# A change to a kernel

A Trainium2 kernel in Tile. Each change is traced through the code before it is run; then its result is given, and at the end why.

## The inputs

From the reference program:

~~~python
kernel_name = 'mk_sandwich_d1_jaxref_r8_07be8e'
~~~

The reference program's inputs, by name, type and shape:

~~~text
L0_attn_hidden_states: float32 [8, 512, 128]
L0_attn_Wq: float32 [256, 128]
L0_attn_Wk: float32 [256, 128]
L0_attn_Wv: float32 [1024, 128]
L0_attn_Wo: float32 [128, 1024]
L0_attn_g_weight: float32 [64]
L0_ffn_Wqkv: float32 [6, 128, 3072]
L0_ffn_q_scale: float32 [6, 64]
L0_ffn_k_scale: float32 [6, 64]
L0_ffn_Wo: float32 [6, 1024, 128]
L0_ffn_ln_g: float32 [6, 128]
L0_ffn_ln_b: float32 [6, 128]
L0_ffn_W1: float32 [6, 128, 682]
L0_ffn_b1: float32 [6, 682]
L0_ffn_W2: float32 [6, 341, 128]
L0_ffn_b2: float32 [6, 128]
~~~

## The kernel

This version passes the check below.

~~~python
from contextlib import ExitStack
import concourse.bass as bass
import concourse.tile as tile
from concourse import mybir
from concourse._compat import with_exitstack
from concourse.masks import make_identity
F32 = mybir.dt.float32
BF16 = mybir.dt.bfloat16
AF = mybir.ActivationFunctionType
ALU = mybir.AluOpType
AX = mybir.AxisListType
PSUM = bass.MemoryType.PSUM
P = 128
DM = 128
H = 16
FD = 16
HD = 64
W = 32
NEG = -(2.0**100)
EPS = 1e-5
FILL = 16
IN_STEP = 98
@with_exitstack
def sandwich_kernel(ctx: ExitStack, tc: tile.TileContext, ins: dict, out: bass.AP):
    nc = tc.nc
    x_d = ins["L0_attn_hidden_states"]
    B, N, _ = x_d.shape
    NB = N // P
    assert B >= 2
    DEPTH = ins["L0_ffn_Wqkv"].shape[0]
    INNER = H * HD
    DI = ins["L0_ffn_W2"].shape[1]
    CH = [(c, min(P, DI - c)) for c in range(0, DI, P)]
    NCH = len(CH)
    const = ctx.enter_context(tc.tile_pool(name="const", bufs=1))
    ident = const.tile([P, P], F32, tag="ident", name="ident")
    make_identity(nc, ident)
    identb = const.tile([P, P], BF16, tag="identb", name="identb")
    nc.vector.tensor_copy(identb, ident)
    eps = const.tile([P, 1], F32, tag="eps", name="eps")
    nc.vector.memset(eps, EPS)
    dram = ctx.enter_context(tc.tile_pool(name="dram", bufs=1, space=bass.MemoryType.DRAM))
    x1 = [dram.tile([P, NB, DM], F32, tag=f"x1_{b}", name=f"x1_{b}") for b in range(B)]
    state = [const.tile([P, N + 1], F32, tag=f"state_{b}", name=f"state_{b}") for b in range(B)]
    for b in range(B):
        nc.vector.memset(state[b][HD:P, 0:1], 0.0)
    NV = 3 * DEPTH + 2 * NCH * DEPTH
    vec = const.tile([P, NV + 1], F32, tag="vec", name="vec")
    g_c, b_c, b2_c = (vec[:, i * DEPTH : (i + 1) * DEPTH] for i in range(3))
    b1_c = vec[:, 3 * DEPTH : NV].rearrange("p (c l) -> p c l", l=DEPTH)
    gw = vec[:, NV : NV + 1]
    mask = const.tile([P, 2 * W], BF16, tag="mask", name="mask")
    mask0 = const.tile([P, 2 * W], BF16, tag="mask0", name="mask0")
    each = const.tile([2 * W, P], BF16, tag="each", name="each")
    for a in range(2):
        for w in range(4):
            nc.vector.tensor_copy(
                each[W * a : W * (a + 1), W * w : W * (w + 1)], ident[W * a : W * (a + 1), W * a : W * (a + 1)]
            )
    def transposed(ps, src, rows, cols):
        nc.tensor.transpose(ps[:cols, :rows], src, ident[:rows, :rows])
    tables, exps, divisions, copies, pcopies, maxima = [], [], [], [], [], []
    def log_and_exp(behind):
        ld = nc.scalar.preload_act_table_set("natural_log_exp_and_others")
        if behind is not None:
            issue_behind(ld, behind)
        tables.append(ld)
    def gelu_only():
        ld = nc.scalar.preload_act_table_set("gelu_and_others")
        issue_behind(ld, pcopies[-1])
        issue_behind(ld, exps[-1])
        tables.append(ld)
    def issue_behind(later, earlier):
        tc.add_manual_dep(
            later.ins, earlier.ins.name,
            mybir.DependencyInfo(mybir.DependencyClass.NoSync, mybir.DependencyReason.DATA),
            reason="order on an engine",
        )
    def inverse_root(dst, src, bias=0.0):
        ln = nc.scalar.activation(dst, src, AF.Ln, bias=bias)
        issue_behind(ln, tables[-1])
        exps.append(nc.scalar.activation(dst, dst, AF.Exp, scale=-0.5))
    def layer_norm(pool, dst, src, nb, by_log=False, later=False):
        st = pool.tile([P, nb, 6], F32, tag="ln_st", name="ln_st")
        mv = pool.tile([P, nb, 2], F32, tag="ln_mv", name="ln_mv")
        rs = pool.tile([P, nb], F32, tag="ln_rs", name="ln_rs")
        for j in range(nb):
            nc.vector.bn_stats(st[:, j, :], src[:, j, :])
        for j in range(nb):
            nc.vector.bn_aggr(mv[:, j, :], st[:, j, :])
        if by_log:
            inverse_root(rs, mv[:, :, 1], eps)
        else:
            nc.vector.tensor_scalar(rs, mv[:, :, 1], EPS, None, ALU.add)
            nc.scalar.activation(rs, rs, AF.Sqrt)
            nc.vector.reciprocal(rs, rs)
        def last(behind=None):
            for j in range(nb):
                t = nc.vector.tensor_scalar(
                    dst[:, j, :], src[:, j, :], mv[:, j, 0:1], rs[:, j : j + 1], ALU.subtract, ALU.mult
                )
                if behind is not None:
                    issue_behind(t, behind)
        if later:
            return last
        last()
    psum = ctx.enter_context(tc.tile_pool(name="psum", bufs=2, space=PSUM))
    wl = ctx.enter_context(tc.tile_pool(name="wl", bufs=2))
    f2 = ctx.enter_context(tc.tile_pool(name="f2", bufs=2))
    f3 = ctx.enter_context(tc.tile_pool(name="f3", bufs=3))
    f1 = ctx.enter_context(tc.tile_pool(name="f1", bufs=1))
    HF = HD // 2
    NP = H // 2
    NQ = H // 4
    xin = {}
    def load_x(b):
        t = f2.tile([P, NP, W + P], F32, tag="kT", name=f"xin_{b}")
        xin[b] = t.rearrange("p a b -> p (a b)")[:, : NB * DM].rearrange("p (n d) -> p n d", d=DM)
        nc.sync.dma_start(xin[b], x_d[b].rearrange("(n p) d -> p n d", p=P))
    tw = wl.tile([P, 3, 2, 512], F32, tag="wqkv", name="tw")
    a_w = ins["attn_w"].rearrange("p (t s c) -> p t s c", t=3, s=2)
    nc.sync.dma_start(tw[:, 0], a_w[:, 0])
    load_x(0)
    nc.sync.dma_start(tw[:, 1], a_w[:, 1])
    nc.sync.dma_start(tw[:, 2], a_w[:, 2])
    nc.sync.dma_start(vec, ins["vectors"])
    wqk = tw[:, 0]
    wvT = tw[:, 1].rearrange("p s c -> p (s c)")
    woT = tw[:, 2].rearrange("p s (c d) -> p (s c) d", d=DM)
    keep = const.tile([P, P], F32, tag="keep", name="keep")
    nc.gpsimd.memset(keep, 1.0)
    nc.gpsimd.affine_select(
        out=keep, in_=keep, compare_op=ALU.is_ge, fill=0.0, base=0, pattern=[[1, P]], channel_multiplier=-1,
    )
    same = const.tile([P, P], F32, tag="same", name="same")
    nc.vector.memset(same, 0.0)
    for a in range(2):
        nc.vector.memset(same[HD * a : HD * (a + 1), HD * a : HD * (a + 1)], 1.0)
    eps4 = const.tile([P, 1], F32, tag="eps4", name="eps4")
    nc.vector.memset(eps4, 4.0 * EPS)
    t = f3.tile([P, 2, 512], F32, tag="v0", name="tri")
    tri = t.rearrange("p a b -> p (a b)")[:, : 2 * P].rearrange("p (a b) -> p a b", b=P)
    nc.gpsimd.memset(tri, 0.0)
    nc.gpsimd.affine_select(
        out=tri[:, 0, :], in_=tri[:, 0, :], compare_op=ALU.is_ge, fill=NEG,
        base=0, pattern=[[1, P]], channel_multiplier=-1,
    )
    nc.gpsimd.affine_select(
        out=tri[:, 1, :], in_=tri[:, 1, :], compare_op=ALU.is_ge, fill=NEG,
        base=0, pattern=[[-1, P]], channel_multiplier=1,
    )
    for qd in range(4):
        r = slice(qd * W, (qd + 1) * W)
        nc.vector.tensor_copy(mask[r].rearrange("p (s j) -> p s j", s=2), tri[r, :, r])
    nc.vector.tensor_copy(mask0, mask)
    nc.vector.memset(mask0[0:W, 0:W], NEG)
    NG = NQ * B
    bt = [dict() for _ in range(B)]
    gr = [dict() for _ in range(NG)]
    def norm_in(b):
        if b + 1 < B:
            load_x(b + 1)
        bt[b]["xl"] = xl = f1.tile([P, NB, DM], F32, tag="xn", name=f"xl_{b}")
        layer_norm(f2, xl, xin.pop(b), NB, by_log=True)
    def in_by_features(b):
        xl = bt[b].pop("xl")
        ps = psum.tile([P, NB, P], F32, tag="tr", name="tr")
        for j in range(NB):
            transposed(ps[:, j, :], xl[:, j, :], P, P)
        bt[b]["xlT"] = xlT = f2.tile([P, N], F32, tag="ge", name=f"xlT_{b}")
        nc.scalar.copy(xlT, ps.rearrange("p a b -> p (a b)"))
        cb = f2.tile([P, NB], F32, tag="cb", name=f"cb_{b}")
        nc.vector.memset(cb[:, 0:1], 0.0)
        nc.vector.tensor_reduce(cb[:, 1:NB], ps[:, : NB - 1, :], AX.X, ALU.add)
        for j in range(2, NB):
            nc.vector.tensor_tensor(cb[:, j : j + 1], cb[:, j : j + 1], cb[:, j - 1 : j], ALU.add)
        bt[b]["cb"] = cb
    def sums_before(b):
        ps = psum.tile([P, NP, NB], F32, tag="tr", name="vs")
        for c in range(NP):
            nc.tensor.matmul(ps[:, c, :], wvT[:, c * P : (c + 1) * P], bt[b]["cb"], start=True, stop=True)
        bt[b]["vs"] = vs = f2.tile([P, NP, NB], F32, tag="vs", name=f"vs_{b}")
        nc.vector.tensor_copy(vs, ps)
    def project_qk(G):
        b, g = divmod(G, NQ)
        gr[G]["qk"] = qk = f2.tile([P, 2, N], F32, tag="pe", name=f"tqk_{G}")
        for s in range(2):
            ps = psum.tile([P, N], F32, tag="tr", name="qk")
            nc.tensor.matmul(ps, wqk[:, s, g * P : (g + 1) * P], bt[b]["xlT"], start=True, stop=True)
            nc.scalar.copy(qk[:, s], ps)
    def project_v(G):
        b, g = divmod(G, NQ)
        gr[G]["v"] = v = f3.tile([P, NB, 4 * HD], F32, tag="v0", name=f"tv_{G}")
        for j0 in range(0, NB, 2):
            ps = psum.tile([P, 2, 4 * HD], F32, tag="tr", name="vv")
            for j in range(2):
                nc.tensor.matmul(
                    ps[:, j], bt[b]["xlT"][:, (j0 + j) * P : (j0 + j + 1) * P],
                    wvT[:, g * 4 * HD : (g + 1) * 4 * HD], start=True, stop=True,
                )
            nc.vector.tensor_copy(v[:, j0 : j0 + 2], ps)
    STEPS = [[0], [1], [2, 3]]
    steps = [(G, s) for G in range(NG) for s in range(len(STEPS))]
    def squares(k):
        G, s = steps[k]
        qk = gr[G]["qk"]
        sc = [psum.tile([P, 2, N], F32, tag="mm", name="sc") for _ in range(2)]
        at_, places = 0, []
        for m in STEPS[s]:
            n = N - m * P
            for h in range(4):
                r = slice(32 * h, 32 * h + 32)
                nc.tensor.matmul(
                    sc[h // 2][:, h % 2, at_ : at_ + n],
                    qk[r, 1, m * P : (m + 1) * P], qk[r, 0, m * P :], start=True, stop=True,
                    skip_group_check=True,
                )
            places.append((m, at_, n))
            at_ += n
        am = f2.tile([P, 4, 512], F32, tag=("qk", "v2")[k % 2], name="am")
        for i in range(2):
            nc.scalar.activation(
                am[:, 2 * i : 2 * i + 2, :at_], sc[i][:, :, :at_], AF.Square, bias=1.0, scale=0.25
            )
        for m, o, n in places:
            nc.vector.scalar_tensor_tensor(
                am[:, :, o : o + P], am[:, :, o : o + P], 1.0,
                keep.unsqueeze(1).to_broadcast([P, 4, P]), ALU.add, ALU.mult,
            )
        gr[G]["am", s] = am, places
    def weigh(k):
        G, s = steps[k]
        b, g = divmod(G, NQ)
        if s == 0:
            gr[G]["y"] = psum.tile([P, 2, N], F32, tag="s", name="y", bufs=1)
        y, v = gr[G]["y"], gr[G]["v"]
        am, places = gr[G].pop(("am", s))
        for m, o, n in places:
            for h in range(4):
                r = slice(HD * (h % 2), HD * (h % 2 + 1))
                nc.tensor.matmul(
                    y[r, h // 2, m * P :], v[:, m, h * HD : (h + 1) * HD], am[:, h, o : o + n],
                    start=(m == 0), stop=(m == NB - 1), skip_group_check=True,
                )
        if s == len(STEPS) - 1:
            yT = f2.tile([P, 2, NB, P], F32, tag="sq", name="yT")
            with tc.high_priority():
                for i in range(2):
                    nc.vector.tensor_tensor(
                        yT[:, i], y[:, i].rearrange("p (n m) -> p n m", m=P),
                        bt[b]["vs"][:, 2 * g + i, :].unsqueeze(2).to_broadcast([P, NB, P]), ALU.add,
                    )
            ysq = f2.tile([P, 2, N], F32, tag="t1", name="ysq")
            nc.scalar.activation(ysq, yT.rearrange("p a n m -> p a (n m)"), AF.Square)
            gr[G]["yT"], gr[G]["ysq"] = yT, ysq
    def head_norm(G):
        yT, ysq = gr[G].pop("yT"), gr[G].pop("ysq")
        rs = f2.tile([P, 2, N], F32, tag="t2", name="rs")
        for i in range(2):
            ps = psum.tile([P, N], F32, tag="tr", name="ms")
            nc.tensor.matmul(ps, same, ysq[:, i], start=True, stop=True)
            ln = nc.scalar.activation(rs[:, i], ps, AF.Ln, bias=eps4, scale=1.0 / HD)
            issue_behind(ln, tables[-1])
        exps.append(nc.scalar.activation(rs, rs, AF.Exp, scale=-0.5))
        gr[G]["yn"] = yn = f1.tile([P, 2, N], F32, tag=("qT", "pT", "on", "oT")[G % NQ], name="yn")
        nc.vector.scalar_tensor_tensor(
            yn.rearrange("p a n -> p (a n)"), yT.rearrange("p a n m -> p (a n m)"), gw,
            rs.rearrange("p a n -> p (a n)"), ALU.mult, ALU.mult,
        )
    def attn_out(b):
        po = psum.tile([P, NB, DM], F32, tag="tr", name="po")
        for nb in range(NB):
            for c in range(NP):
                nc.tensor.matmul(
                    po[:, nb, :], gr[NQ * b + c // 2]["yn"][:, c % 2, nb * P : (nb + 1) * P], woT[:, c, :],
                    start=(c == 0), stop=(c == NP - 1),
                )
        xr = f1.tile([P, NB, DM], F32, tag="xr", name="xr")
        nc.sync.dma_start(xr, x_d[b].rearrange("(n p) d -> p n d", p=P))
        t = f1.tile([P, NCH, N], F32, tag="gT", name="ao")
        ao = t[:, 0].rearrange("p (n d) -> p n d", d=DM)
        layer_norm(f2, ao, po, NB, by_log=True)
        nc.gpsimd.tensor_tensor(xr, xr, ao, ALU.add)
        nc.sync.dma_start(x1[b], xr)
        t = f1.tile([P, N], F32, tag="xnT", name="xs")
        bt[b]["xs"] = xs = t.rearrange("p (n d) -> p n d", d=DM)
        layer_norm(f2, xs, xr, NB, by_log=True)
    def to_state(b):
        xs = bt[b].pop("xs")
        ps = psum.tile([P, NB, P], F32, tag="tr", name="tr")
        for j in range(NB):
            transposed(ps[:, j, :], xs[:, j, :], P, P)
        pf = ps.rearrange("p a b -> p (a b)")
        for a in range(2):
            r = slice(HD * a, HD * (a + 1))
            nc.vector.tensor_copy(state[b][r, a : N + a], pf[r])
    def slot(k):
        G, ph = divmod(k, len(STEPS))
        b, g = divmod(G, NQ)
        if k < len(steps):
            squares(k)
        if ph == 0 and 0 <= G - 2 < NG:
            head_norm(G - 2)
        if ph == 1 and G + 1 < NG:
            project_qk(G + 1)
        if ph == 2 and G + 1 < NG:
            project_v(G + 1)
        if g == 0 and ph == 1 and b + 1 < B:
            norm_in(b + 1)
        if g == 1 and ph == 0 and b + 1 < B:
            in_by_features(b + 1)
        if g == 1 and ph == 1 and b + 1 < B:
            sums_before(b + 1)
        if g == 1 and ph == 2 and b >= 1 and k < len(steps):
            attn_out(b - 1)
        if g == 2 and ph == 2 and b >= 1 and k < len(steps):
            to_state(b - 1)
        if 0 <= k - 2 < len(steps):
            weigh(k - 2)
    rot = const.tile([P, 4, NB, HD], F32, tag="rot", name="rot")
    nc.sync.dma_start(rot, ins["rotary"].rearrange("k (n p) d -> p k n d", p=P))
    qks = const.tile([P, 2, DEPTH, HD], F32, tag="qks", name="qks")
    for s, nm in enumerate(("q_scale", "k_scale")):
        nc.sync.dma_start(
            qks[:, s].rearrange("p l d -> p (l d)"),
            ins[f"L0_ffn_{nm}"].rearrange("l d -> (l d)").partition_broadcast(P),
        )
    def load_layer(l):
        wqkv = wl.tile([P, 3, 2, 512], F32, tag="wqkv", name=f"wqkv_{l}")
        nc.sync.dma_start(
            wqkv, ins["L0_ffn_Wqkv"][l].rearrange("p (t s c) -> p t s c", t=3, s=2)
        )
        wo = wl.tile([P, NP, DM], F32, tag="wo", name=f"wo_{l}")
        nc.sync.dma_start(wo, ins["L0_ffn_Wo"][l].rearrange("(c p) d -> p c d", p=P))
        w1 = wl.tile([P, 2 * DI], F32, tag="w1", name=f"w1_{l}")
        nc.sync.dma_start(w1, ins["L0_ffn_W1"][l])
        w2 = wl.tile([P, NCH, DM], F32, tag="w2", name=f"w2_{l}")
        for c, (c0, cn) in enumerate(CH):
            nc.sync.dma_start(w2[:cn, c, :], ins["L0_ffn_W2"][l, c0 : c0 + cn, :])
        tab = wl.tile([P, 4, NB, HD], F32, tag="tab", name=f"tab_{l}")
        for s in range(2):
            sc = qks[:, s, l, :]
            nc.gpsimd.tensor_tensor(
                tab[:, 2 * s], rot[:, 2 * s], sc.unsqueeze(1).to_broadcast([P, NB, HD]), ALU.mult
            )
            for a, o in ((0, HF), (HF, 0)):
                nc.gpsimd.tensor_tensor(
                    tab[:, 2 * s + 1, :, a : a + HF],
                    rot[:, 2 * s + 1, :, a : a + HF],
                    sc[:, o : o + HF].unsqueeze(1).to_broadcast([P, NB, HF]),
                    ALU.mult,
                )
        return dict(wqkv=wqkv, wo=wo, w1=w1, w2=w2, tab=tab)
    def proj(u, s):
        L, b, j = u["L"], u["b"], u["j"]
        wqkv, tab = L["wqkv"], L["tab"]
        lhs = state[b][:, j * P : (j + 1) * P]
        if s == 0:
            u["ss"] = f2.tile([P, 2, H], F32, tag="ss", name="ss")
            u["qk"] = f2.tile([P, 2, H, 2, HF], F32, tag="qk", name="qk")
        ss, qk = u["ss"], u["qk"]
        ps = psum.tile([P, 2, H, HF], F32, tag="mm", name="mm")
        for a in range(2):
            nc.tensor.matmul(
                ps[:, a].rearrange("p h d -> p (h d)"), lhs, wqkv[:, s, a, :], start=True, stop=True
            )
        sq = f2.tile([P, H, 2, HF], F32, tag="sq", name="sq")
        t1 = f2.tile([P, 2, H, HF], F32, tag="t1", name="t1")
        t2 = f2.tile([P, 2, H, HF], F32, tag="t2", name="t2")
        def turned():
            nc.vector.tensor_tensor(
                t2, ps[:, ::-1],
                tab[:, 2 * s + 1, j, :].rearrange("p (a d) -> p a d", a=2).unsqueeze(2)
                .to_broadcast([P, 2, H, HF]),
                ALU.mult,
            )
        def straight():
            nc.vector.tensor_tensor(
                t1, ps,
                tab[:, 2 * s, j, :].rearrange("p (a d) -> p a d", a=2).unsqueeze(2)
                .to_broadcast([P, 2, H, HF]),
                ALU.mult,
            )
        def squared(a):
            nc.scalar.activation(sq[:, :, a, :], ps[:, a], AF.Square)
        turned()
        straight()
        squared(0)
        squared(1)
        u["sq", s] = sq
        nc.gpsimd.tensor_tensor(qk[:, s].rearrange("p h a d -> p a h d"), t1, t2, ALU.add)
    def sum_squares(u, s):
        su = nc.vector.tensor_reduce(
            u["ss"][:, s], u["sq", s].rearrange("p h a d -> p h (a d)"), AX.X, ALU.add
        )
        if divisions:
            issue_behind(su, divisions[-1])
    def unit_length(u):
        ss, qk = u["ss"], u["qk"]
        inverse_root(ss, ss)
        nc.gpsimd.tensor_scalar(ss, ss, 1e12, None, ALU.min)
        for i in range(2):
            t = qk[:, i].rearrange("p h a d -> p h (a d)")
            nc.gpsimd.tensor_tensor(
                t, t, ss[:, i, :].unsqueeze(2).to_broadcast([P, H, HD]), ALU.mult
            )
    def values(u):
        L, b, j = u["L"], u["b"], u["j"]
        lhs = state[b][:, j * P : (j + 1) * P]
        v0 = f3.tile([P, 2, 512], F32, tag="v0", name="v0")
        ps = psum.tile([P, 2, 512], F32, tag="mm", name="mm")
        for p in range(2):
            nc.tensor.matmul(ps[:, p, :], lhs, L["wqkv"][:, 2, p, :], start=True, stop=True)
        u["v0"], u["v0ps"] = v0, ps
    def spread(u):
        j, v0 = u["j"], u["v0"]
        cp = nc.scalar.copy(v0, u.pop("v0ps"))
        if copies:
            issue_behind(cp, copies[-1])
        v2 = f2.tile([P, 4, 512], F32, tag="v2", name="v2")
        for p in range(2):
            if j == 0:
                nc.gpsimd.memset(v2[HD * p : HD * p + W, 0, :], 0.0)
            else:
                nc.sync.dma_start(v2[HD * p : HD * p + W, 0, :], u["B"]["v0"][P - W : P, p, :])
            nc.sync.dma_start(v2[HD * p + W : HD * (p + 1), 0, :], v0[0:W, p, :])
            for w in range(1, 4):
                nc.sync.dma_start(
                    v2[HD * p : HD * (p + 1), w, :], v0[W * (w - 1) : W * (w + 1), p, :]
                )
        u["B"]["v0"] = v0
        u["v2"] = v2
    def by_features(u, c, which=(0, 1)):
        j, qk, B_ = u["j"], u["qk"], u["B"]
        if c == 0:
            u["qT"] = f1.tile([P, NP, P], F32, tag="qT", name="qT")
            if j == 0:
                B_["kT"] = f2.tile([P, NP, W + P], F32, tag="kT", name="kT")
                nc.gpsimd.memset(B_["kT"][:, :, :W], 0.0)
            u["kT"] = B_["kT"]
        for s in which if isinstance(which, tuple) else (which,):
            ps = psum.tile([P, 4, P], F32, tag="tr", name="tr")
            for i in range(4):
                h0 = 2 * (c + i)
                transposed(ps[:, i, :], qk[:, s, h0 : h0 + 2].rearrange("p h a d -> p (h a d)"), P, P)
            dst = u["qT"][:, c : c + 4, :] if s == 0 else u["kT"][:, c : c + 4, W:]
            with tc.high_priority():
                copies.append(nc.scalar.copy(dst, ps))
        if c == NP - 4 and s == 1 and j < NB - 1:
            B_["kT"] = f2.tile([P, NP, W + P], F32, tag="kT", name="kT")
            nc.gpsimd.tensor_copy(B_["kT"][:, :, :W], u["kT"][:, :, P:])
    def scores(u):
        qT, kT = u["qT"], u["kT"]
        sp = psum.tile([P, 2, NP, 2 * W], F32, tag="s", name="sp", bufs=1)
        for p in range(2):
            r = slice(W * p, W * (p + 1))
            lhs, mk = (identb, mask0) if u["j"] == 0 else (each[r], mask[r])
            nc.tensor.matmul(
                sp[:, p], lhs, mk.unsqueeze(1).to_broadcast([lhs.shape[0], NP, 2 * W]),
                start=True, stop=False, skip_group_check=True,
            )
        for pair in range(NP):
            for w in range(4):
                for p in range(2):
                    nc.tensor.matmul(
                        sp[W * w : W * (w + 1), p, pair, :],
                        qT[HD * p : HD * (p + 1), pair, W * w : W * (w + 1)],
                        kT[HD * p : HD * (p + 1), pair, W * w : W * (w + 2)],
                        start=False, stop=True, skip_group_check=True,
                    )
        mx = f2.tile([P, 2, NP], F32, tag="mx", name="mx")
        with tc.high_priority():
            maxima.append(nc.vector.tensor_reduce(mx, sp, AX.X, ALU.max, negate=True))
        pe = f2.tile([P, NP, 2, 2 * W], F32, tag="pe", name="pe")
        for pair in range(NP):
            for p in range(2):
                ex = nc.scalar.activation(
                    pe[:, pair, p, :], sp[:, p, pair, :], AF.Exp, bias=mx[:, p, pair : pair + 1]
                )
                issue_behind(ex, tables[-1])
        exps.append(ex)
        su = f2.tile([P, NP, 2], F32, tag="su", name="su")
        nc.vector.tensor_reduce(su, pe, AX.X, ALU.add)
        nc.vector.reciprocal(su, su)
        u["pe"], u["su"] = pe, su
    def by_keys(u):
        pe = u["pe"]
        u["pT"] = pT = f1.tile([P, NP, P], F32, tag="pT", name="pT")
        for c in range(0, NP, 4):
            ps = psum.tile([P, 4, P], F32, tag="tr", name="tr")
            for i in range(4):
                transposed(ps[:, i, :], pe[:, c + i].rearrange("p a k -> p (a k)"), P, P)
            with tc.high_priority():
                pcopies.append(nc.scalar.copy(pT[:, c : c + 4, :], ps))
    def weigh_values(u):
        v2, pT, su = u["v2"], u["pT"], u["su"]
        po = psum.tile([P, 2, NP, HD], F32, tag="s", name="po", bufs=1)
        for pair in range(NP):
            for w in range(4):
                for p in range(2):
                    r = slice(HD * p, HD * (p + 1))
                    nc.tensor.matmul(
                        po[W * w : W * (w + 1), p, pair, :],
                        pT[r, pair, W * w : W * (w + 1)],
                        v2[r, w, HD * pair : HD * (pair + 1)],
                        start=True, stop=True,
                    )
        u["on"] = on = f1.tile([P, NP, 2, HD], F32, tag="on", name="on")
        with tc.high_priority():
            dv = nc.vector.tensor_tensor(
                on.rearrange("t c p d -> t p c d"), po,
                su.rearrange("t c p -> t p c").unsqueeze(3).to_broadcast([P, 2, NP, HD]), ALU.mult,
            )
        divisions.append(dv)
    def out_by_features(u):
        on = u["on"]
        u["oT"] = oT = f1.tile([P, NP, P], F32, tag="oT", name="oT")
        for c in range(0, NP, 4):
            ps = psum.tile([P, 4, P], F32, tag="tr", name="tr")
            for i in range(4):
                transposed(ps[:, i, :], on[:, c + i].rearrange("p a d -> p (a d)"), P, P)
            with tc.high_priority():
                nc.scalar.copy(oT[:, c : c + 4, :], ps)
    def out_project(u):
        L, b, j, oT = u["L"], u["b"], u["j"], u["oT"]
        py = psum.tile([P, P], F32, tag="s", name="py", bufs=1)
        for c in range(NP):
            nc.tensor.matmul(py, L["wo"][:, c, :], oT[:, c, :], start=(c == 0), stop=(c == NP - 1))
        for a in range(2):
            r = slice(HD * a, HD * (a + 1))
            sl = state[b][r, j * P + a : (j + 1) * P + a]
            with tc.high_priority():
                nc.vector.tensor_tensor(sl, py[r], sl, ALU.add)
    def feed_norm(u):
        b = u["b"]
        ps = psum.tile([P, NB, P], F32, tag="mm", name="nx")
        for j in range(NB):
            transposed(ps[:, j, :], state[b][:, j * P : (j + 1) * P], P, P)
        u["xn"] = xn = f1.tile([P, NB, DM], F32, tag="xn", name="xn")
        u["normed"] = layer_norm(f2, xn, ps, NB, by_log=True, later=True)
    def feed_normed(u):
        u.pop("normed")(maxima[-1])
    def feed_hidden(u, c):
        L, l, xnT, gT = u["L"], u["l"], u["xnT"], u["gT"]
        w1 = L["w1"]
        c0, cn = CH[c]
        pg = psum.tile([P, 2, N], F32, tag="mm", name="mm")
        nc.tensor.matmul(pg[:cn, 0], w1[:, DI + c0 : DI + c0 + cn], xnT, start=True, stop=True)
        nc.tensor.addr_align(FILL, offset=FILL // 2)
        nc.tensor.matmul(pg[:cn, 1], w1[:, c0 : c0 + cn], xnT, start=True, stop=True)
        if c < NCH - 1:
            nc.tensor.addr_align(FILL, offset=FILL // 2)
        ge = f2.tile([P, N], F32, tag="ge", name="ge")
        gelu = nc.scalar.activation(ge[:cn], pg[:cn, 0], AF.Gelu, bias=b1_c[:cn, NCH + c, l : l + 1])
        with tc.high_priority():
            nc.vector.scalar_tensor_tensor(
                gT[:cn, c, :], pg[:cn, 1], b1_c[:cn, c, l : l + 1], ge[:cn], ALU.add, ALU.mult
            )
        issue_behind(gelu, tables[-1])
        if c == NCH - 1:
            log_and_exp(gelu)
    def feed_first(u):
        l, xn = u["l"], u["xn"]
        ps = psum.tile([P, NB, P], F32, tag="tr", name="tr")
        for j in range(NB):
            transposed(ps[:, j, :], xn[:, j, :], P, P)
        u["xnT"] = xnT = f1.tile([P, N], F32, tag="xnT", name="xnT")
        with tc.high_priority():
            nc.vector.tensor_scalar(
                xnT, ps.rearrange("p a b -> p (a b)"), g_c[:, l : l + 1], b_c[:, l : l + 1], ALU.mult, ALU.add
            )
    def feed_middle(u):
        u["gT"] = f1.tile([P, NCH, N], F32, tag="gT", name="gT")
        for c in range(NCH):
            feed_hidden(u, c)
    def feed_last(u):
        L, l, b, gT = u["L"], u["l"], u["b"], u["gT"]
        py = psum.tile([P, N], F32, tag="mm", name="py")
        for c, (c0, cn) in enumerate(CH):
            nc.tensor.matmul(
                py, L["w2"][:cn, c, :], gT[:cn, c, :], start=(c == 0), stop=(c == NCH - 1)
            )
        last = l == DEPTH - 1
        if last:
            u["fs"] = fs = f1.tile([P, N], F32, tag="fs", name="fs")
        for a in range(2):
            r = slice(HD * a, HD * (a + 1))
            sl = state[b][r, a : N + a]
            nc.vector.scalar_tensor_tensor(
                fs[r] if last else sl, py[r], b2_c[r, l : l + 1], sl, ALU.add, ALU.add
            )
    def out_by_tokens(u):
        fs = u["fs"]
        u["out"] = ps = psum.tile([P, NB, P], F32, tag="tr", name="tr")
        for j in range(NB):
            transposed(ps[:, j, :], fs[:, j * P : (j + 1) * P], P, P)
        if u["b"] < B - 1:
            u["out"] = fo = f1.tile([P, NB, DM], F32, tag="fo", name="fo")
            nc.scalar.copy(fo, ps)
    def store(u):
        b, src = u["b"], u["out"]
        fo = src if b < B - 1 else f1.tile([P, NB, DM], F32, tag="fo", name="fo")
        layer_norm(f2, fo, src, NB, by_log=True)
        xr = f1.tile([P, NB, DM], F32, tag="xr", name="xr")
        nc.sync.dma_start(xr, x1[b])
        nc.gpsimd.tensor_tensor(fo, fo, xr, ALU.add)
        nc.sync.dma_start(out[b].rearrange("(n p) d -> p n d", p=P), fo)
    log_and_exp(None)
    units = []
    for l in range(DEPTH):
        for b in range(B):
            whole = {}
            units += [dict(l=l, b=b, j=j, B=whole) for j in range(NB)]
    layers = {}
    def at(t, lag, step, *args, ends=False):
        if 0 <= t - lag < len(units) and (not ends or units[t - lag]["j"] == NB - 1):
            step(units[t - lag], *args)
    with tc.manual_schedule(engines={mybir.EngineType.PE}):
        norm_in(0)
        in_by_features(0)
        project_qk(0)
        project_v(0)
        sums_before(0)
        layers[0] = load_layer(0)
        for k in range(len(steps) + 2):
            slot(k)
        for t in range(len(units) + 7):
            if t < len(units):
                u = units[t]
                if u["l"] not in layers:
                    layers[u["l"]] = load_layer(u["l"])
                u["L"] = layers[u["l"]]
            gelus = 0 <= t - 5 < len(units) and units[t - 5]["j"] == NB - 1
            at(t, 0, proj, 0)
            at(t, 0, proj, 1)
            if t % NB == 1 and NB < t < len(units):
                nc.tensor.addr_align(128, offset=IN_STEP)
            at(t, 2, by_keys)
            if gelus:
                gelu_only()
            at(t, 3, out_project)
            if t == 0:
                head_norm(NG - 1)
            if t == 1:
                attn_out(B - 1)
            at(t, 1, by_features, 0)
            at(t, 2, weigh_values)
            at(t, 1, by_features, 4, 0)
            at(t, 0, values)
            if t == 3:
                to_state(B - 1)
            at(t, 0, sum_squares, 0)
            at(t, 0, sum_squares, 1)
            if not gelus:
                at(t, 0, unit_length)
            at(t, 1, by_features, 4, 1)
            at(t, 0, spread)
            at(t, 3, feed_norm, ends=True)
            at(t, 4, feed_first, ends=True)
            ends = 9 + NB * B * (DEPTH - 1) <= t < len(units) + 5
            if ends:
                at(t, 9, out_by_tokens, ends=True)
            at(t, 5, feed_middle, ends=True)
            if gelus:
                at(t, 0, unit_length)
            if ends:
                at(t, 9, store, ends=True)
            at(t, 6, feed_last, ends=True)
            at(t, 1, scores)
            if t == len(units) + 5:
                at(t, 6, out_by_tokens)
                at(t, 6, store)
            at(t, 3, feed_normed, ends=True)
            at(t, 2, out_by_features)
def _rotary(n):
    import numpy as np
    f = np.float32
    half = np.arange(0, HD, 2, dtype=f)
    inv_freq = f(1.0) / f(10000.0) ** (half / f(HD))
    t = np.arange(n, dtype=f)
    ang = t[:, None] * inv_freq[None, :]
    base = (half + f(0.4 * HD)) / f(1.4 * HD)
    power = (t - f(n // 2)) / f(W // 2)
    scale = base[None, :] ** power[:, None]
    scale = np.concatenate([scale, scale], -1)
    cos = np.concatenate([np.cos(ang), np.cos(ang)], -1)
    sin = np.concatenate([-np.sin(ang), np.sin(ang)], -1)
    inv = f(1.0) / scale
    return np.stack([f(8.0) * cos * scale, f(8.0) * sin * scale, cos * inv, sin * inv]).astype(f)
def _vectors(given):
    import numpy as np
    cols = [given[f"L0_ffn_{nm}"].T for nm in ("ln_g", "ln_b", "b2")]
    b1 = given["L0_ffn_b1"]
    di = b1.shape[1] // 2
    for s in range(2):
        for c in range(0, di, P):
            n = min(P, di - c)
            part = np.zeros((P, b1.shape[0]), np.float32)
            part[:n] = b1[:, s * di + c : s * di + c + n].T
            cols.append(part)
    cols.append(np.tile(given["L0_attn_g_weight"], 2)[:, None])
    return np.ascontiguousarray(np.concatenate(cols, 1))
def _attn_weights(given):
    import numpy as np
    parts = []
    for nm in ("Wq", "Wk"):
        w = given[f"L0_attn_{nm}"].reshape(H, FD, DM)
        parts.append(np.pad(w, ((0, 0), (0, FD), (0, 0))).reshape(2 * FD * H, DM).T)
    parts.append(given["L0_attn_Wv"].T)
    parts.append(given["L0_attn_Wo"].T.reshape(H // 2, P, DM).transpose(1, 0, 2).reshape(P, H // 2 * DM))
    return np.ascontiguousarray(np.concatenate(parts, 1))
_INS = [
    "L0_attn_hidden_states", "L0_attn_Wq", "L0_attn_Wk", "L0_attn_Wv", "L0_attn_Wo", "L0_attn_g_weight",
    "L0_ffn_Wqkv", "L0_ffn_q_scale", "L0_ffn_k_scale", "L0_ffn_Wo", "L0_ffn_ln_g", "L0_ffn_ln_b",
    "L0_ffn_W1", "L0_ffn_b1", "L0_ffn_W2", "L0_ffn_b2",
]
def kernel(**inputs):
    import numpy as np
    import concourse.bacc as bacc
    from concourse.bass_utils import run_bass_kernel_spmd
    nc = bacc.Bacc("TRN2", target_bir_lowering=False, num_devices=1)
    given = {name: np.ascontiguousarray(inputs[name]) for name in _INS}
    w = given["L0_ffn_Wqkv"]
    d, m, _ = w.shape
    w = w.reshape(d, m, 3, H * HD)
    wq = w[:, :, :2].reshape(d, m, 2, H, 2, HD // 2).transpose(0, 1, 2, 4, 3, 5).reshape(d, m, 2, H * HD)
    wv = w[:, :, 2:].reshape(d, m, 1, H // 2, 2, HD).transpose(0, 1, 2, 4, 3, 5).reshape(d, m, 1, H * HD)
    given["L0_ffn_Wqkv"] = np.ascontiguousarray(np.concatenate([wq, wv], 2).reshape(d, m, 3 * H * HD))
    given["rotary"] = _rotary(given["L0_attn_hidden_states"].shape[1])
    given["vectors"] = _vectors(given)
    given["attn_w"] = _attn_weights(given)
    for nm in ("attn_Wq", "attn_Wk", "attn_Wv", "attn_Wo", "attn_g_weight",
               "ffn_ln_g", "ffn_ln_b", "ffn_b1", "ffn_b2"):
        del given[f"L0_{nm}"]
    arrays, aps = {}, {}
    for name, a in given.items():
        arrays[f"in_{name}_dram"] = a
        aps[name] = nc.dram_tensor(
            f"in_{name}_dram", a.shape, mybir.dt.from_np(a.dtype), kind="ExternalInput"
        ).ap()
    shape = given["L0_attn_hidden_states"].shape
    out = nc.dram_tensor("out_0_dram", shape, F32, kind="ExternalOutput").ap()
    with tile.TileContext(nc) as tc:
        sandwich_kernel(tc, aps, out)
    r = run_bass_kernel_spmd(nc, [arrays], core_ids=[0])
    return r.results[0]["out_0_dram"]
~~~

## The check

Each version is built for the chip and then run in the instruction-level simulator with its race detector on. The run must end, and the outputs must be finite and agree with the reference within bounds. A version can fail by a data race, a semaphore race, a deadlock, NaN or inf, wrong values, a read of memory that it has not written, or a refusal by the build. The simulator fills memory that was never written with NaN and refuses most reads of bytes that still belong to an earlier tile. Tile gives a tile its slot at its first write; tiles of one tag take their slots in the order in which the code first writes them, while other ready work may be reordered; a deadlock over slots is found when the kernel is built.

## Change 1, to the kernel above

~~~diff
--- before.py
+++ after.py
@@ -88,12 +88,6 @@
             nc.vector.bn_stats(st[:, j, :], src[:, j, :])
         for j in range(nb):
             nc.vector.bn_aggr(mv[:, j, :], st[:, j, :])
-        if by_log:
-            inverse_root(rs, mv[:, :, 1], eps)
-        else:
-            nc.vector.tensor_scalar(rs, mv[:, :, 1], EPS, None, ALU.add)
-            nc.scalar.activation(rs, rs, AF.Sqrt)
-            nc.vector.reciprocal(rs, rs)
         def last(behind=None):
             for j in range(nb):
                 t = nc.vector.tensor_scalar(
@@ -101,6 +95,14 @@
                 )
                 if behind is not None:
                     issue_behind(t, behind)
+        if later == "roots":
+            return lambda: inverse_root(rs, mv[:, :, 1], eps), last
+        if by_log:
+            inverse_root(rs, mv[:, :, 1], eps)
+        else:
+            nc.vector.tensor_scalar(rs, mv[:, :, 1], EPS, None, ALU.add)
+            nc.scalar.activation(rs, rs, AF.Sqrt)
+            nc.vector.reciprocal(rs, rs)
         if later:
             return last
         last()
@@ -597,10 +599,14 @@
         if u["b"] < B - 1:
             u["out"] = fo = f1.tile([P, NB, DM], F32, tag="fo", name="fo")
             nc.scalar.copy(fo, ps)
-    def store(u):
-        b, src = u["b"], u["out"]
-        fo = src if b < B - 1 else f1.tile([P, NB, DM], F32, tag="fo", name="fo")
-        layer_norm(f2, fo, src, NB, by_log=True)
+    def out_stats(u):
+        u["fo"] = fo = u["out"] if u["b"] < B - 1 else f1.tile([P, NB, DM], F32, tag="fo", name="fo")
+        u["roots"], u["normed"] = layer_norm(f2, fo, u["out"], NB, later="roots")
+    def out_roots(u):
+        u.pop("roots")()
+    def store(u, behind=True):
+        b, fo = u["b"], u["fo"]
+        u.pop("normed")(maxima[-1] if behind else None)
         xr = f1.tile([P, NB, DM], F32, tag="xr", name="xr")
         nc.sync.dma_start(xr, x1[b])
         nc.gpsimd.tensor_tensor(fo, fo, xr, ALU.add)
@@ -658,18 +664,24 @@
             at(t, 3, feed_norm, ends=True)
             at(t, 4, feed_first, ends=True)
             ends = 9 + NB * B * (DEPTH - 1) <= t < len(units) + 5
+            after = 10 + NB * B * (DEPTH - 1) <= t < len(units) + 6
+            if after:
+                at(t, 10, out_roots, ends=True)
             if ends:
                 at(t, 9, out_by_tokens, ends=True)
+                at(t, 9, out_stats, ends=True)
             at(t, 5, feed_middle, ends=True)
             if gelus:
                 at(t, 0, unit_length)
-            if ends:
-                at(t, 9, store, ends=True)
             at(t, 6, feed_last, ends=True)
             at(t, 1, scores)
+            if after:
+                at(t, 10, store, ends=True)
             if t == len(units) + 5:
                 at(t, 6, out_by_tokens)
-                at(t, 6, store)
+                at(t, 6, out_stats)
+                at(t, 6, out_roots)
+                at(t, 6, store, False)
             at(t, 3, feed_normed, ends=True)
             at(t, 2, out_by_features)
 def _rotary(n):
~~~

### Trace

1. The diff in order.
   - `layer_norm`: `last` is now defined before the root computation. A new exit for `later == "roots"` returns a lambda and `last`. It uses `ln_st`, `ln_mv` and `ln_rs` (pool f2, bufs=2).
   - `store` is split into `out_stats` (takes `fo`, runs the statistics), `out_roots` (Ln and Exp on ScalarE) and `store` (normalise, add `xr`, DMA out). The tags are `fo` and `xr` (f1, bufs=1).
   - The scale step in `store` gains an order edge to `maxima[-1]`.
   - In the main loop, `after` is new. Roots and store move to lag 10, and statistics stay at lag 9.
   - The final block calls the three parts at lag 6, with `behind` False.

2. Python meaning of the new return. In `return lambda: inverse_root(rs, mv[:, :, 1], eps), last`, the comma ends the lambda body, so the value is a pair and the unpacking into `u["roots"], u["normed"]` works. `feed_norm` passes `later=True`, and `True == "roots"` is false, so it still computes roots and returns `last`. Calls with `later=False` compute roots and then call `last()`. `out_stats` leaves `by_log` at False, but the early exit precedes that branch, so no Sqrt is issued.

3. Do the two windows cover the same units? `STEPS` covers blocks 0 to 3, so NB is 4. Let U = len(units) = 4·B·DEPTH, and let F = 4·B·(DEPTH-1) be the first unit of the last layer. `ends` admits i = t-9 from F to U-5. `after` admits i = t-10 from F to U-5.
   - First trip: i = F+3, with tokens and statistics at t = F+12, roots and store at t = F+13.
   - A middle one: i = F+7, at t = F+16 and F+17.
   - Last of these: i = U-5 (b = B-2), at t = U+4 and U+5. The loop runs to U+6, so t = U+5 is reached.
   - Unit U-1 (b = B-1) is handled at t = U+5 with lag 6.
   
   Every batch therefore gets statistics, roots and store exactly once, in that order.

4. Dictionary keys. `normed` is first set by `feed_norm` at lag 3 and popped by `feed_normed` at lag 3. It is set again at lag 9 and popped at lag 10, so the two uses do not overlap. `fo` and `roots` are set in `out_stats` before either is read. `at(t, 6, store, False)` forwards False through `*args`.

5. The `fo` slot, one buffer. For b < B-1, `nc.scalar.copy(fo, ps)` writes it at t = i+9, and its last reader is the output DMA in `store` at t = i+10. The next copy comes at i+13. Does the final tile collide at t = U+5? In that trip `at(t, 10, store)` for b = B-2 is issued before the final `out_stats`, which calls `f1.tile` for b = B-1. That tile is first written by the scaling in the following `store`. All accesses to the old tile are earlier in code and none waits on the new one, so there is no cycle.

6. The statistics tiles now live across trips. Unit i is 3 mod 4, so statistics fall at t = 0 mod 4 and roots and store at t = 1 mod 4. `feed_norm` falls at t = 2 mod 4, and its scaling runs later in the same trip. The `attn_out` norms end at t = 1, before any t ≥ 12. No third tile of a tag arises between statistics and scaling. At t = U+5 the old norm is stored before the final one begins. `rs` is first written by the Ln in `out_roots`, before `last` reads it. `mv` is written by `bn_aggr` before that Ln.

7. Does the new edge to `maxima[-1]` close a loop? At t = i+10 `scores` is called before `store`. While t ≤ U, `maxima[-1]` is the reduce from this trip (unit t-1); at U+5 it is the one from t = U. Both ends are VectorE instructions, and the reduce comes earlier in code. Its producers are PE matmuls into `sp`, with `qT`, `kT` and the masks as inputs. None reads `fo`, `mv` or `rs`. `sp` needs the single `s` slot, whose earlier holders `py` and `po` are released by VectorE work that does not depend on this store. The cycle suspicion closes.

8. Could Ln or Exp meet the gelu table? The Trainium skill's ScalarE page says a function missing from the active set gives a wrong result without a fault.
   - `gelu_only` runs when t-5 is 3 mod 4, thus at t = 0 mod 4. The following `feed_middle` ends with `log_and_exp(gelu)` in that trip. At t = 1 mod 4, `tables[-1]` is that log/exp load, and `issue_behind(ln, tables[-1])` places Ln after it. Exp reads the Ln result in `rs`, so it follows too.
   - Can the next gelu load pass the moved Exp? The next `gelu_only` is three trips later. With b = B-3 the roots fall at t = U+1, after the last `scores` at t = U, so this Exp is itself `exps[-1]` and the load at U+4 has an edge to it. For earlier batches, later score exps are the anchor. The moved Exp has no direct edge there, but its statistics were issued a trip earlier and its priority precedes three trips of other ScalarE work. The old placement also came before those score exps without its own edge. Nothing in the diff delays its inputs until gelu.
   - The roots for b = B-2 run at U+5, after the last gelu group at U+4, with no later gelu load.

9. PSUM. For b < B-1 the `tr` tile is released after the ScalarE copy, as before, and statistics read SBUF. For b = B-1, `bn_stats` and scaling read the `tr` tile in the same trip, with no other `tr` tile created afterwards. Each VectorE instruction has one PSUM input and writes SBUF fp32, which is legal. PE instructions keep their order, since the moved parts contain none and `out_by_tokens` stays in place.

10. Data at the end. `xr` loads `x1[b]`, and GpSimd adds two SBUF tiles. The `xr` slot is reused only after the previous add, one store earlier. The output DMA reads `fo` after that add. Tile tracks all these accesses. The arithmetic is unchanged: same eps, exponent -0.5 and scale operands. No new tag or size appears, so space is unchanged.

11. Weighing. Coverage, slots, keys and order edges all close. The riskiest new access is the delayed Exp on `rs` against the table switches. It is held by `issue_behind(ln, tables[-1])` in front, and behind by the `exps[-1]` edge at U+4 or by its earlier place in priority. A pass is the forecast, with a little doubt left for scheduler behaviour.

Verdict before the run: it passes the check (chance of passing: 91 in 100).

### Result

The version passed the check. It also gave the right result on a Trainium2 chip.

## Why change 1 passed

A near version deadlocked:

~~~text
DeadlockException: Deadlock detected!
Tile xr_58412 (needed by I-58413, InstDMACopy from kernel.py::611) is waiting for a slot of tag 'xr' (without tag= or offset=, a tile's tag is its name) of pool 'f1' (bufs=1); all of that tag's slots are held by xr_58404.
Tile fo_58386 (needed by I-58400, InstTensorScalarPtr from kernel.py::93) is waiting for a slot of tag 'fo' (without tag= or offset=, a tile's tag is its name) of pool 'f1' (bufs=1); all of that tag's slots are held by fo_58334.
If the tiles on a line above must be live at the same time, raise bufs= for their tag or give some of them another tag.
  line 755, in kernel: with tile.TileContext(nc) as tc:
~~~

From that version to this one:

~~~diff
--- before.py
+++ after.py
@@ -676,4 +676,6 @@
             at(t, 6, feed_last, ends=True)
             at(t, 1, scores)
+            if after:
+                at(t, 10, store, ends=True)
             if t == len(units) + 5:
                 at(t, 6, out_by_tokens)
@@ -682,6 +684,4 @@
                 at(t, 6, store, False)
             at(t, 3, feed_normed, ends=True)
-            if after:
-                at(t, 10, store, ends=True)
             at(t, 2, out_by_features)
 def _rotary(n):
~~~

The easiest place to break is the trip `t == len(units) + 5`, where two stores meet: lag 10 for batch B-2 and lag 6 for batch B-1. Tags `fo` and `xr` sit in `f1` with bufs=1. The B-2 `fo` was filled a trip earlier and stays live until its store. The passing version calls `at(t, 10, store, ends=True)` before the final block, so the scaling, add and output DMA of B-2 precede the first writes of the last `fo` and `xr`.

The near version put that call after the block. Its message then reads as a ring. `fo_58386`, first written by the scaling I-58400, waits for `fo_58334`, likely the B-2 tile. `fo_58334` cannot be released until the B-2 store is done, which needs `xr_58412` for the DMA I-58413. That waits for `xr_58404`, likely the last batch's, whose add needs `fo_58386`. The rule comes from the task text and the message: tiles of one tag get their slots in the code's order of first writes, and a one-slot tag must be released by its old holder first. The moved call is the only difference between the versions.

The trace in hindsight. The forecast was right. Step 5 decided it: it asked about the final trip and placed every access to the old `fo` before the new one; step 10 adds the `xr` reuse.

Step 8 is false where it says of the B-3 roots at U+1 that "this Exp is itself `exps[-1]`". `feed_norm` for unit U-1 runs at t = U+2 with `by_log=True`, and its `inverse_root` appends a later Exp. The edge of `gelu_only` at U+4 therefore goes to that Exp. Step 11 repeats the error in "the `exps[-1]` edge at U+4". What remains is the step's own fallback, earlier issue and priority, a reliance on the scheduler; the right result on the chip shows no harm from it in this build.

To carry over. When a stage is delayed so that two lags of it meet in one trip, check for each one-slot tag that the older tile's last reader is called before the newer tile's first write, and that two such tags are not taken in crossed order.
